# A change to a kernel

A Trainium2 kernel in raw Bass. Each change is traced through the code before it is run; then its result is given, and at the end why.

## The inputs

The reference program's inputs, by name, type and shape:

~~~text
x: float32 [2, 128, 256]
ctx_1024: float32 [2, 2048, 128]
mask_BxS2_bf1: bool [2, 2048]
L0_xattn_Wq: float32 [256, 2048]
L0_xattn_Wk: float32 [128, 1024]
L0_xattn_Wv: float32 [128, 1024]
L0_xattn_Wo: float32 [2048, 256]
L0_attn_w_q: float32 [256, 2048]
L0_attn_w_kv: float32 [256, 1024]
L0_attn_w_dense: float32 [2048, 256]
L0_ffn_gate_w: float32 [256, 16]
L0_ffn_expert_bias: float32 [16]
L0_ffn_shared_gate_w: float32 [256, 128]
L0_ffn_shared_up_w: float32 [256, 128]
L0_ffn_shared_down_w: float32 [128, 256]
L0_ffn_experts_gate_up: float32 [16, 256, 256]
L0_ffn_experts_down: float32 [16, 128, 256]
~~~

## The kernel

This version passes the check below. Parts that the changes do not touch are left out, as marked.

~~~python
from contextlib import ExitStack
import concourse.bass as bass
from concourse import mybir
ALU = mybir.AluOpType
ACT = mybir.ActivationFunctionType
AX = mybir.AxisListType
F32 = mybir.dt.float32
F32R = mybir.dt.float32r
U8 = mybir.dt.uint8
P = 128
NEG = -1e38
EPS = 1e-5
def after(eng, sem, value):
    if not isinstance(value, int) or value > 0:
        eng.wait_ge(sem, value)
def perceiver_layer(nc, x, ctx_tokens, key_mask, xq_w, xk_w, xv_w, xo_w, sq_w, skv_w, sd_w,
                    gate_w, expert_bias, sh_gate_w, sh_up_w, sh_down_w, ex_gu_w, ex_down_w, out):
    B, T, H = x.shape
    _, KEYS, VIS = ctx_tokens.shape
    assert B == 2 and T == P and VIS == P and H == 2 * P
    HB = H // P
    XH = xq_w.shape[1] // P
    G = xk_w.shape[1] // P
    J = XH // G
    NBLK = KEYS // P
    CH = 512
    NCH = KEYS // CH
    SCALE = float(P) ** -0.5
    SH = sq_w.shape[1] // P
    R = skv_w.shape[1] // (2 * P)
    HR = SH // R
    E = gate_w.shape[1]
    F = ex_down_w.shape[1]
    RING = 4
    assert J == 2 and NCH == 4 and HR == 4 and F == P and E % RING == 0
    SPU = J * NCH
    STEPS = 2 * SPU
    LAG_T = SPU + 2
    LAG_A = LAG_T + 2
    NT = G * STEPS
    PTR = 4
# ... lines 42 to 52 left out
    with ExitStack() as stack:
        def sb(name, shape, dt=F32):
            return stack.enter_context(nc.sbuf_tensor(name, shape, dt))
        def sem(name):
            return stack.enter_context(nc.semaphore(name))
# ... lines 58 to 63 left out
        causal = sb("causal", [P, P])
# ... lines 65 to 112 left out
        wq2_hi, wq2_lo = parts_hi[:, 0:1024], parts_lo[:, 0:1024]
        wkv2_hi, wkv2_lo = parts_hi[:, 1024:1536], parts_lo[:, 1024:1536]
# ... lines 115 to 121 left out
        q2T = work[:, 0:1024].rearrange("p (h t) -> p h t", h=HR)
        k2T = work[:, 1024:1280]
        v2 = work[:, 1280:1536].rearrange("p (b d) -> p b d", b=B)
        p2 = work[:, 1536:2560].rearrange("p (b h k) -> p b h k", b=B, h=HR)
        p2T = work[:, 2560:3584].rearrange("p (b n) -> p b n", b=B)
        nm2 = work[:, 4608:4616].rearrange("p (b h) -> p b h", b=B)
# ... lines 128 to 131 left out
        bank = [stack.enter_context(nc.psum_tensor(f"bank{i}", [P, CH], F32)) for i in range(8)]
        S_BANK, PT_BANK, O_BANK = bank[0:2], bank[2:4], bank[4:6]
        WQK_BANK, QYO_BANK = bank[6], bank[7]
# ... lines 135 to 141 left out
        xnT_psum, xnT_hi_ready, xnT_ready = sem("xnT_psum"), sem("xnT_hi_ready"), sem("xnT_ready")
# ... lines 143 to 149 left out
        qk_psum, qk_hi_ready, qk_lo_ready = sem("qk_psum"), sem("qk_hi_ready"), sem("qk_lo_ready")
        scores, masked, negmax_ready, exps = sem("scores"), sem("masked"), sem("negmax_ready"), sem("exps")
        pT_psum, pT_hi_ready, pT_lo_ready = sem("pT_psum"), sem("pT_hi_ready"), sem("pT_lo_ready")
        av = sem("av")
        rden_step = sem("rden_step")
        oT_hi_ready, oT_ready, y_psum, yT_hi_ready, yT_ready, out_psum, added = (
            sem("oT_hi_ready"), sem("oT_ready"), sem("y_psum"), sem("yT_hi_ready"), sem("yT_ready"),
            sem("out_psum"), sem("added"))
        ld_wq2, ld_wkv2, ld_wd2 = sem("ld_wq2"), sem("ld_wkv2"), sem("ld_wd2")
        wq2_hi_ready, wkv2_hi_ready, wd2_hi_ready = sem("wq2_hi_ready"), sem("wkv2_hi_ready"), sem("wd2_hi_ready")
        wq2_ready, wkv2_ready, wd2_ready = sem("wq2_ready"), sem("wkv2_ready"), sem("wd2_ready")
        qa_psum, qb_psum, kv2_psum = sem("qa_psum"), sem("qb_psum"), sem("kv2_psum")
        qa_ready, qb_ready, k2_ready, v2_ready = sem("qa_ready"), sem("qb_ready"), sem("k2_ready"), sem("v2_ready")
        s2_psum, s2_masked, s2_negmax, s2_exps, s2_rden, s2_probs = (
            sem("s2_psum"), sem("s2_masked"), sem("s2_negmax"), sem("s2_exps"), sem("s2_rden"), sem("s2_probs"))
        p2T_psum, p2T_ready, c2_psum, c2_hi_ready, c2_ready, d2_psum, added2 = (
            sem("p2T_psum"), sem("p2T_ready"), sem("c2_psum"), sem("c2_hi_ready"), sem("c2_ready"),
            sem("d2_psum"), sem("added2"))
        ld_gate = sem("ld_gate")
        ld_gu = [sem(f"ld_gu{i}") for i in range(RING)]
        ld_dn = [sem(f"ld_dn{i}") for i in range(RING)]
        gate_split, gu_hi_ready, gu_ready = sem("gate_split"), sem("gu_hi_ready"), sem("gu_ready")
        logits, gate_exp, route_step = sem("logits"), sem("gate_exp"), sem("route_step")
        gu_psum, silu_ready, h_ready, down_psum, added3 = (
            sem("gu_psum"), sem("silu_ready"), sem("h_ready"), sem("down_psum"), sem("added3"))
# ... lines 175 to 177 left out
        def _(sp):
            sp.dma_start(resid[:], x_v).then_inc(ld_x, 16)
            def load_q(g):
                after(sp, wq_ready, g)
                sp.dma_start(wq[:], xq_v[g]).then_inc(ld_wq, 16)
                after(sp, wkT_psum, g)
                sp.dma_start(wk[:], xk_v[g]).then_inc(ld_wk, 16)
            def load_o(g):
                after(sp, wo_ready, g)
                sp.dma_start(wv[:], xv_v[g]).then_inc(ld_wv, 16)
                sp.dma_start(wo[:], xo_v[g]).then_inc(ld_wo, 16)
            def load_mask(b):
                sp.dma_start(mask8[:, b, :], key_mask[b:b + 1, :].broadcast_to([P, KEYS])).then_inc(ld_mask[b], 16)
            load_q(0)
            load_mask(0)
# ... lines 193 to 205 left out
            def load_qkv(r):
                after(sp, wq2_ready, r)
                sp.dma_start(wq2.rearrange("p (k e) -> p k e", k=HB), sq_v[r]).then_inc(ld_wq2, 16)
                after(sp, wkv2_ready, r)
                for i in range(2):
                    sp.dma_start(wkv2.rearrange("p (k s e) -> p k s e", k=HB, s=2)[:, :, i, :],
                                 skv_v[r, i]).then_inc(ld_wkv2, 16)
            def load_d(r):
                after(sp, wd2_ready, r)
                sp.dma_start(wd2.rearrange("p (h n) -> p h n", h=HR), sd_v[r]).then_inc(ld_wd2, 16)
            load_qkv(0)
            load_d(0)
# ... lines 218 to 228 left out
            def load_expert(i, s):
                m = RING * i + s
                sp.wait_ge(gu_ready, m - RING + 1)
                sp.dma_start(ring_gu[:, s], exgu_v[m - 1]).then_inc(ld_gu[s], 16)
                sp.wait_ge(down_psum, m - RING + 1)
                sp.dma_start(ring_dn[:, s, :], ex_down_w[m - 1]).then_inc(ld_dn[s], 16)
# ... lines 235 to 243 left out
        def _(pool):
            pool.memset(ident[:], 0.0).then_inc(consts, 1)
            pool.memset(causal[:], 0.0).then_inc(consts, 1)
            pool.memset(minus_half[:], -0.5).then_inc(consts, 1)
            pool.iota(rank[:, 0, :], [[-1, E]], base=E, channel_multiplier=0,
# ... lines 249 to 256 left out
            def power(b, n):
                pool.wait_ge(ln_stat, 3 * (B * n + b + 1))
                pool.tensor_tensor(rstd[:, b], var_eps[:, b], minus_half[:], ALU.pow).then_inc(ln_pow, 1)
            def rest(dst, src, hi, ready):
                pool.tensor_tensor(dst, src, hi.bitcast(F32), ALU.subtract).then_inc(ready, 1)
            def split_wq(g):
                flat = "p k e -> p (k e)"
                after(pool, q_psum, g)
                pool.wait_ge(ld_wq, 16 * (g + 1))
                pool.tensor_tensor(wq_hi[:].rearrange(flat), wq[:].rearrange(flat), ones[:],
                                   ALU.mult).then_inc(wq_hi_ready, 1)
                pool.wait_ge(wq_hi_ready, g + 1)
                rest(wq_lo[:].rearrange(flat), wq[:].rearrange(flat), wq_hi[:].rearrange(flat), wq_ready)
            def split_o(g):
                after(pool, out_psum, 2 * g)
                pool.wait_ge(ld_wv, 16 * (g + 1))
                pool.tensor_tensor(wv_hi[:], wv[:], ones[:, 0:P], ALU.mult).then_inc(wv_hi_ready, 1)
                pool.wait_ge(ld_wo, 16 * (g + 1))
                pool.tensor_tensor(wo_hi[:], wo[:], ones[:].rearrange("p (j n) -> p j n", j=J),
                                   ALU.mult).then_inc(wo_hi_ready, 1)
                pool.wait_ge(wv_hi_ready, g + 1)
                rest(wv_lo[:], wv[:], wv_hi[:], wv_ready)
                pool.wait_ge(wo_hi_ready, g + 1)
                rest(wo_lo[:], wo[:], wo_hi[:], wo_ready)
            def ctx_rest(b):
                pool.wait_ge(ctx_hi_ready, b + 1)
                rest(ctx_lo[:, b].rearrange("p i d -> p (i d)"), ctx_raw[:, b * KEYS:(b + 1) * KEYS],
                     ctx_hi[:, b].rearrange("p i d -> p (i d)"), ctx_lo_ready)
# ... lines 285 to 300 left out
            def split_qkv(r):
                pool.wait_ge(wq2_hi_ready, r + 1)
                rest(wq2_lo, wq2, wq2_hi, wq2_ready)
                pool.wait_ge(wkv2_hi_ready, r + 1)
                rest(wkv2_lo, wkv2, wkv2_hi, wkv2_ready)
            def split_d(r):
                pool.wait_ge(wd2_hi_ready, r + 1)
                rest(wd2_lo, wd2, wd2_hi, wd2_ready)
            def normalise(r):
                for b in range(B):
                    pool.wait_ge(s2_rden, 2 * r + b + 1)
                    pool.tensor_tensor(p2[:, b], p2[:, b], rd2[:, b].unsqueeze(2).broadcast_to([P, HR, P]),
                                       ALU.mult).then_inc(s2_probs, 1)
# ... lines 314 to 327 left out
            def split_expert(i, s):
                pool.wait_ge(gu_hi_ready, RING * i + s + 1)
                rest(gu_lo[:, s], ring_gu[:, s].rearrange("p k f -> p (k f)"), gu_hi[:, s], gu_ready)
# ... lines 331 to 341 left out
        def _(pe):
            def product(dst, w, x, start, stop):
                pe.matmul(dst, w[1], x[0], start=start, stop=False)
                pe.matmul(dst, w[0], x[1], start=False, stop=False)
                return pe.matmul(dst, w[0], x[0], start=False, stop=stop)
            def ctx_chunk(c):
                b, k = divmod(c, NCH)
                pe.wait_ge(ld_ctx[c], 16)
                if c == 0:
                    pe.wait_ge(consts, 6)
                if c >= 4:
                    pe.wait_ge(ctxT_lo_ready, c - 3)
                for i in range(4):
                    blk = b * NBLK + 4 * k + i
                    last = pe.transpose(bank[2 + c % 4][:, i * P:(i + 1) * P], ctx_raw[:, blk * P:(blk + 1) * P], ident[:])
                last.then_inc(ctxT_psum, 1)
            def xn_transpose(b, n, dst):
                pe.wait_ge(xn_ready, B * n + b + 1)
                for k in range(HB):
                    last = pe.transpose(dst[:, k * P:(k + 1) * P], xn[:, b, k * P:(k + 1) * P], ident[:])
                last.then_inc(xnT_psum, 1)
            def wk_transpose(g):
                pe.wait_ge(ld_wk, 16 * (g + 1))
                after(pe, qk_lo_ready, 2 * g)
                pe.transpose(WQK_BANK[:, 0:P], wk[:], ident[:]).then_inc(wkT_psum, 1)
            def q_project(g, j):
                if j == 0:
                    pe.wait_ge(wq_ready, g + 1)
                for k in range(HB):
                    cols = slice(j * P, (j + 1) * P)
                    last = product(QYO_BANK[:].rearrange("p (b j t) -> p j b t", b=B, j=J)[:, j],
                                   (wq_hi[:, k, cols], wq_lo[:, k, cols]),
                                   [v[:, k, :].rearrange("p (b t) -> p b t", b=B) for v in (xnT_hi, xnT_lo)],
                                   k == 0, k == HB - 1)
                if j == J - 1:
                    last.then_inc(q_psum, 1)
            def q_fold(g):
                pe.wait_ge(wkT_ready, g + 1)
                pe.wait_ge(q_ready, g + 1)
                product(WQK_BANK[:], (wkT_hi[:], wkT_lo[:]), (qT_hi[:], qT_lo[:]), True, True).then_inc(qk_psum, 1)
            def step(g, n, scores_on, trans_on, av_on, fold_on, out_on):
                N = STEPS * g + n
                if scores_on:
# ... lines 385 to 392 left out
                    pe.matmul(S_BANK[n % 2][:], qk_hi[:, b, j], ctxT_hi[:, b, keys],
                              start=False, stop=True).then_inc(scores, 1)
                if trans_on:
                    t = N - LAG_T
                    p, b = (n - LAG_T) % SPU, (n - LAG_T) // SPU % 2
                    if p in (0, SPU // 2):
                        pe.wait_ge(exps, 4 * (2 * g + (n - LAG_T) // SPU) + (3 if p == 0 else 4))
                    after(pe, pT_lo_ready, t - 1)
                    for i in range(2):
                        for j in range(J):
                            at = (i * J + j) * P
                            last = pe.transpose(PT_BANK[n % 2][:, at:at + P],
                                                probs[:, b, j, (2 * p + i) * P:(2 * p + i + 1) * P], ident[:])
                    last.then_inc(pT_psum, 1)
                if out_on and n in (5, 13):
                    u = 2 * (g - 1) + n // SPU
# ... lines 409 to 417 left out
                if out_on and n in (6, 14):
# ... lines 419 to 422 left out
                    for j in range(J):
                        rows = slice(j * T, (j + 1) * T)
                        last = product(QYO_BANK[:, j * H:(j + 1) * H], (yT_hi[:, rows], yT_lo[:, rows]),
                                       (wo_hi[:, j], wo_lo[:, j]), True, True)
                    last.then_inc(out_psum, 1)
                if av_on:
                    a = N - LAG_A
# ... lines 430 to 432 left out
                    for i in range(2):
# ... lines 434 to 437 left out
                        last = pe.matmul(dst, ctx_hi[:, b, blk], pT_hi[:, s, cols], start=False, stop=(blk == NBLK - 1))
                    last.then_inc(av, 1)
                if fold_on and n == 8:
                    wk_transpose(g + 1)
# ... lines 442 to 451 left out
            ctx_chunk(1)
            pe.wait_ge(xnT_ready, B)
            q_project(0, 0)
            q_project(0, 1)
# ... lines 456 to 458 left out
            for n in range(STEPS):
                if n % SPU < NCH:
                    pe.wait_ge(ctxT_lo_ready, n // SPU * NCH + n % SPU + 1)
                if n == LAG_A:
                    pe.wait_ge(ctx_lo_ready, 1)
                step(0, n, True, n >= LAG_T, n >= LAG_A, True, False)
                if n < NCH:
                    ctx_chunk(NCH + n)
            pe.wait_ge(ctx_lo_ready, B)
            with pe.Fori(1, G - 1) as g:
                for n in range(STEPS):
                    step(g, n, True, True, True, True, True)
            for n in range(STEPS):
                step(G - 1, n, True, True, True, False, True)
            for n in range(STEPS):
                step(G, n, False, n < LAG_T, n < LAG_A, False, True)
                if n == LAG_T:
                    xn_transpose(0, 1, WQK_BANK)
            pe.wait_ge(xnT_ready, B + 1)
            xn_transpose(1, 1, WQK_BANK)
            QA, QB, KV, D_BANK = bank[0], bank[1], bank[2], bank[7]
            SC, PC = bank[3:5], bank[5:7]
            XT = [(xnT_hi[:, k, :], xnT_lo[:, k, :]) for k in range(HB)]
            def queries2(r):
                pe.wait_ge(wq2_ready, r + 1)
                for dst, first, done in ((QA, 0, qa_psum), (QB, 2, qb_psum)):
                    for h in range(2):
                        for k in range(HB):
                            at = (k * HR + first + h) * P
                            last = product(dst[:, h * B * T:(h + 1) * B * T],
                                           (wq2_hi[:, at:at + P], wq2_lo[:, at:at + P]), XT[k],
                                           k == 0, k == HB - 1)
                    last.then_inc(done, 1)
            def keys_values2(r):
                pe.wait_ge(wkv2_ready, r + 1)
                after(pe, v2_ready, r)
                for k in range(HB):
                    at = 2 * k * P
                    product(KV[:, 0:B * T], (wkv2_hi[:, at:at + P], wkv2_lo[:, at:at + P]), XT[k],
                            k == 0, k == HB - 1)
                for b in range(B):
                    for k in range(HB):
                        at, rows = (2 * k + 1) * P, slice(b * T, (b + 1) * T)
                        last = product(KV[:, (B + b) * P:(B + b + 1) * P],
                                       (xnT_hi[:, k, rows], xnT_lo[:, k, rows]),
                                       (wkv2_hi[:, at:at + P], wkv2_lo[:, at:at + P]), k == 0, k == HB - 1)
                last.then_inc(kv2_psum, 1)
            def attend2(r):
                pe.wait_ge(v2_ready, r + 1)
                for b in range(B):
                    pe.wait_ge(p2T_ready, 2 * r + b + 1)
                    pe.matmul(PC[b][:], v2[:, b], p2T[:, b], start=True, stop=True).then_inc(c2_psum, 1)
            def dense2(r):
                pe.wait_ge(wd2_ready, r + 1)
                for b in range(B):
                    pe.wait_ge(c2_ready, 2 * r + b + 1)
                    for h in range(HR):
                        cols = slice(h * P, (h + 1) * P)
                        mm = product(D_BANK[:, b * H:(b + 1) * H], (c2_hi[:, b, cols], c2_lo[:, b, cols]),
                                     (wd2_hi[:, h * H:(h + 1) * H], wd2_lo[:, h * H:(h + 1) * H]),
                                     h == 0, h == HR - 1)
                mm.then_inc(d2_psum, 1)
            def group2(r, before, behind):
                pe.wait_ge(qa_ready, r + 1)
                pe.wait_ge(qb_ready, r + 1)
                pe.wait_ge(k2_ready, r + 1)
                for b in range(B):
                    for h in range(HR):
                        mm = pe.matmul(SC[b][:, h * P:(h + 1) * P], q2T[:, h, b * T:(b + 1) * T],
                                       k2T[:, b * T:(b + 1) * T], start=True, stop=True)
                    mm.then_inc(s2_psum, 1)
                if before:
                    attend2(r - 1)
                if behind:
                    queries2(r + 1)
                if before:
                    dense2(r - 1)
                if behind:
                    keys_values2(r + 1)
                for b in range(B):
                    pe.wait_ge(s2_probs, 2 * r + b + 1)
                    for h in range(HR):
                        mm = pe.transpose(PC[b][:, h * P:(h + 1) * P], p2[:, b, h], ident[:])
                    mm.then_inc(p2T_psum, 1)
            pe.wait_ge(xnT_ready, 2 * B)
            queries2(0)
            keys_values2(0)
            group2(0, False, True)
            with pe.Fori(1, R - 1) as r:
                group2(r, True, True)
            group2(R - 1, True, False)
            attend2(R - 1)
            dense2(R - 1)
            GU, DWN = bank[0:2], bank[3:5]
            for b in range(B):
                xn_transpose(b, 2, (bank[2], bank[5])[b])
            pe.wait_ge(xnT_ready, 3 * B)
            def gate_up(i, s):
                m = RING * i + s
                pe.wait_ge(gu_ready, m + 1)
                after(pe, h_ready, m - 1)
                for half in range(2):
                    for k in range(HB):
                        at = (2 * k + half) * F
                        mm = product(GU[s % 2][:, half * B * T:(half + 1) * B * T],
                                     (gu_hi[:, s, at:at + F], gu_lo[:, s, at:at + F]), XT[k], k == 0, k == HB - 1)
                mm.then_inc(gu_psum, 1)
            def down(i, s):
                m = RING * i + s
                pe.wait_ge(ld_dn[s], 16 * (i + 1))
                pe.wait_ge(h_ready, m + 1)
                after(pe, added3, B * (m - 1))
                for b in range(B):
                    mm = pe.matmul(DWN[s % 2][:, b * H:(b + 1) * H], hT[:, s % 2, b * T:(b + 1) * T],
                                   ring_dn[:, s, :], start=True, stop=True)
                mm.then_inc(down_psum, 1)
            gate_up(0, 0)
            pe.wait_ge(gate_split, 2)
            for b in range(B):
                rows = slice(b * T, (b + 1) * T)
                for k in range(HB):
                    for n, (xv, wv_) in enumerate(((xnT_lo, gatew_lo), (xnT_lo, gatew_hi),
                                                   (xnT_hi, gatew_lo), (xnT_hi, gatew_hi))):
                        mm = pe.matmul(bank[6][:, b * E:(b + 1) * E], xv[:, k, rows], wv_[:, k, :],
                                       start=(k == 0 and n == 0), stop=(k == HB - 1 and n == 3))
            mm.then_inc(logits, 1)
            for s in range(1, RING):
                gate_up(0, s)
# ... lines 587 to 598 left out
        def _(act):
# ... lines 600 to 603 left out
            def ctx_chunk(c):
                b, k = divmod(c, NCH)
                act.wait_ge(ctxT_psum, c + 1)
                act.activation(ctxT_hi[:, b, k * CH:(k + 1) * CH], bank[2 + c % 4][:], ACT.Copy).then_inc(ctxT_hi_ready, 1)
            def xnT_copy(b, n, src):
                act.wait_ge(xnT_psum, B * n + b + 1)
                act.activation(xnT_hi[:, :, b * T:(b + 1) * T], src[:, 0:HB * P].rearrange("p (k t) -> p k t", k=HB),
                               ACT.Copy).then_inc(xnT_hi_ready, 1)
            def wkT_copy(g):
                act.wait_ge(wkT_psum, g + 1)
                act.activation(wkT_hi[:], WQK_BANK[:, 0:P], ACT.Copy).then_inc(wkT_hi_ready, 1)
            def q_copy(g):
                act.wait_ge(q_psum, g + 1)
                act.activation(qT_hi[:], QYO_BANK[:], ACT.Copy).then_inc(q_hi_ready, 1)
            def fold_copy(g, b):
                if b == 0:
                    act.wait_ge(qk_psum, g + 1)
                else:
                    act.wait_ge(qk_lo_ready, 2 * g + 1)
                after(act, scores, STEPS * (g - 1) + SPU * (b + 1))
                act.activation(qk_hi[:, b].rearrange("p j t -> p (j t)"), WQK_BANK[:, b * J * T:(b + 1) * J * T],
                               ACT.Copy).then_inc(qk_hi_ready, 1)
            def exp_half(g, du, j, half):
                u = 2 * g + du
                b = du % 2
                if half == 0:
                    act.wait_ge(negmax_ready, 2 * u + j + 1)
                part = probs[:, b, j, half * (KEYS // 2):(half + 1) * (KEYS // 2)]
                act.activation(part, part, ACT.Exp, bias=negmax[:, b, j:j + 1], scale=SCALE,
                               accum_out=den[:, b, j, half:half + 1]).then_inc(exps, 1)
            EXPS = {1: (-1, 1, 0), 3: (-1, 1, 1), 5: (0, 0, 0), 7: (0, 0, 1),
                    9: (0, 1, 0), 11: (0, 1, 1), 13: (1, 0, 0), 15: (1, 0, 1)}
            def step(g, n, exp_on, trans_on, fold_on, fold2_on, out_on):
                t = STEPS * g + n - LAG_T
                if out_on and n in (4, 12):
                    u = 2 * (g - 1) + n // SPU
                    act.wait_ge(av, SPU * (u + 1))
                    act.activation(oT_hi[:], O_BANK[n // SPU][:, 0:J * T], ACT.Copy).then_inc(oT_hi_ready, 1)
                if out_on and n in (5, 13):
                    u = 2 * (g - 1) + n // SPU
                    act.wait_ge(y_psum, u + 1)
                    act.activation(yT_hi[:], QYO_BANK[:, 0:J * T], ACT.Copy).then_inc(yT_hi_ready, 1)
                if exp_on and n in EXPS:
                    exp_half(g, *EXPS[n])
                if trans_on:
                    after(act, av, t - PTR + 1)
                    act.wait_ge(pT_psum, t + 1)
                    act.activation(pT_hi[:, (n - LAG_T) % PTR], PT_BANK[n % 2][:], ACT.Copy).then_inc(pT_hi_ready, 1)
                if fold2_on and n == 0:
                    fold_copy(g, 1)
                if fold_on and n == 9:
                    wkT_copy(g + 1)
                if fold_on and n == 10:
                    q_copy(g + 1)
                if fold_on and n == 13:
                    fold_copy(g + 1, 0)
# ... lines 660 to 672 left out
                    if n == 1:
                        act.wait_ge(ld_mask[1], 16)
                        act.activation(mask_bias[:, 1].rearrange("p (i q) -> p i q", i=NBLK),
                                       mask8[:, 1].rearrange("p (q i) -> p i q", i=NBLK), ACT.Copy,
                                       bias=NEG, scale=-NEG).then_inc(mask1_ready, 1)
                else:
                    step(0, n, n >= 5, n >= LAG_T, True, True, False)
            with act.Fori(1, G - 1) as g:
                for n in range(STEPS):
                    step(g, n, True, True, True, True, True)
            for n in range(STEPS):
                step(G - 1, n, True, True, False, True, True)
            for n in range(STEPS):
                step(G, n, n < 5, n < LAG_T, False, False, True)
                if n == LAG_T:
                    xnT_copy(0, 1, WQK_BANK)
            xnT_copy(1, 1, WQK_BANK)
            QA, KV, PC = bank[0], bank[2], bank[5:7]
            def copy_qk(r):
                after(act, s2_psum, 2 * r)
                act.wait_ge(qa_psum, r + 1)
                act.activation(q2T[:, 0:2].rearrange("p h t -> p (h t)"), QA[:], ACT.Copy).then_inc(qa_ready, 1)
                act.wait_ge(kv2_psum, r + 1)
                act.activation(k2T, KV[:, 0:B * T], ACT.Copy).then_inc(k2_ready, 1)
            def exps2(r, b):
                act.wait_ge(s2_negmax, 2 * r + b + 1)
                for h in range(HR):
                    act.activation(p2[:, b, h], p2[:, b, h], ACT.Exp, bias=nm2[:, b, h:h + 1],
                                   accum_out=ds2[:, b, h:h + 1]).then_inc(s2_exps, 1)
            def copy_c(r):
                for b in range(B):
                    act.wait_ge(c2_psum, 2 * r + b + 1)
                    act.activation(c2_hi[:, b], PC[b][:], ACT.Copy).then_inc(c2_hi_ready, 1)
            def group2(r, before, behind):
                exps2(r, 0)
                if before:
                    copy_c(r - 1)
                exps2(r, 1)
                if behind:
                    copy_qk(r + 1)
                for b in range(B):
                    act.wait_ge(p2T_psum, 2 * r + b + 1)
                    act.activation(p2T[:, b], PC[b][:], ACT.Copy).then_inc(p2T_ready, 1)
            copy_qk(0)
            group2(0, False, True)
            with act.Fori(1, R - 1) as r:
                group2(r, True, True)
            group2(R - 1, True, False)
            copy_c(R - 1)
            GU = bank[0:2]
            for b in range(B):
                xnT_copy(b, 2, (bank[2], bank[5])[b])
            act.wait_ge(logits, 1)
            act.activation(route[:, 0].rearrange("p b e -> p (b e)"), bank[6][:, 0:B * E], ACT.Exp,
                           scale=-1.0).then_inc(gate_exp, 1)
            def silu(m, s):
                after(act, h_ready, m - 1)
                act.wait_ge(gu_psum, m + 1)
                act.activation(sg[:, s % 2], GU[s % 2][:, 0:B * T], ACT.Silu).then_inc(silu_ready, 1)
# ... lines 732 to 738 left out
        def _(dve):
            def norm_stats(b, n):
                o = 3 * (B * n + b)
                dve.bn_stats(stats[:, b, :], resid[:, b, :]).then_inc(ln_stat, 1)
                dve.wait_ge(ln_stat, o + 1)
                dve.bn_aggr(meanvar[:, b, :], stats[:, b, :]).then_inc(ln_stat, 1)
                dve.wait_ge(ln_stat, o + 2)
                dve.tensor_scalar(var_eps[:, b], meanvar[:, b, 1:2], EPS, None, ALU.add).then_inc(ln_stat, 1)
            def norm_apply(b, n):
                dve.wait_ge(ln_pow, B * n + b + 1)
                after(dve, xnT_psum, B * (n - 1) + b + 1)
                dve.tensor_scalar(xn[:, b, :], resid[:, b, :], meanvar[:, b, 0:1], rstd[:, b],
                                  ALU.subtract, ALU.mult).then_inc(xn_ready, 1)
            def xnT_rest(b, n, src):
                dve.wait_ge(xnT_hi_ready, B * n + b + 1)
                dve.tensor_tensor(xnT_lo[:, :, b * T:(b + 1) * T], src[:, 0:HB * P].rearrange("p (k t) -> p k t", k=HB),
                                  xnT_hi[:, :, b * T:(b + 1) * T].bitcast(F32), ALU.subtract).then_inc(xnT_ready, 1)
            def ctx_chunk(c):
                b, k = divmod(c, NCH)
                dve.wait_ge(ctxT_hi_ready, c + 1)
                cols = slice(k * CH, (k + 1) * CH)
                dve.tensor_tensor(ctxT_lo[:, b, cols], bank[2 + c % 4][:], ctxT_hi[:, b, cols].bitcast(F32),
                                  ALU.subtract).then_inc(ctxT_lo_ready, 1)
            def ctx_round(b):
                for k in range(NCH):
                    dve.wait_ge(ld_ctx[b * NCH + k], 16)
                dve.tensor_copy(ctx_hi[:, b].rearrange("p i d -> p (i d)"),
                                ctx_raw[:, b * KEYS:(b + 1) * KEYS]).then_inc(ctx_hi_ready, 1)
            def fold_rest(g, b):
                dve.wait_ge(qk_hi_ready, 2 * g + b + 1)
                dve.tensor_tensor(qk_lo[:, b].rearrange("p j t -> p (j t)"), WQK_BANK[:, b * J * T:(b + 1) * J * T],
                                  qk_hi[:, b].bitcast(F32).rearrange("p j t -> p (j t)"),
                                  ALU.subtract).then_inc(qk_lo_ready, 1)
            def rest_of(lo, src, hi, hi_ready, count, ready):
                dve.wait_ge(hi_ready, count + 1)
                dve.tensor_tensor(lo[:], src[:, 0:lo.shape[1]], hi[:].bitcast(F32), ALU.subtract).then_inc(ready, 1)
            def wkT_rest(g):
                rest_of(wkT_lo, WQK_BANK, wkT_hi, wkT_hi_ready, g, wkT_ready)
            def q_rest(g):
                rest_of(qT_lo, QYO_BANK, qT_hi, q_hi_ready, g, q_ready)
            def denominators(g, du):
                u, b = 2 * g + du, du % 2
                dve.wait_ge(exps, 4 * u + 4)
                dve.tensor_tensor(dsum[:, b], den[:, b, :, 0], den[:, b, :, 1], ALU.add).then_inc(rden_step, 1)
                dve.wait_ge(rden_step, 3 * u + 1)
                dve.reciprocal(dsum[:, b], dsum[:, b]).then_inc(rden_step, 1)
                dve.wait_ge(rden_step, 3 * u + 2)
                dve.scalar_tensor_tensor(rden[:, b], rmax[:, b, :, NCH - 1], NEG / 2, dsum[:, b],
                                         ALU.is_gt, ALU.mult).then_inc(rden_step, 1)
            def step(g, n, scores_on, trans_on, fold_on, fold2_on, rden_on, out_on):
                N = STEPS * g + n
                t = N - 1 - LAG_T
                if scores_on:
                    b, j, k = n // SPU, n % SPU // NCH, n % NCH
                    dve.wait_ge(scores, N + 1)
                    after(dve, masked, N)
                if trans_on:
                    dve.wait_ge(pT_hi_ready, t + 1)
                    dve.tensor_tensor(pT_lo[:, (n - 1 - LAG_T) % PTR], PT_BANK[(n - 1) % 2][:],
                                      pT_hi[:, (n - 1 - LAG_T) % PTR].bitcast(F32),
                                      ALU.subtract).then_inc(pT_lo_ready, 1)
                if scores_on:
                    keys = slice(k * CH, (k + 1) * CH)
                    dve.tensor_tensor_reduce(out=probs[:, b, j, keys], in0=S_BANK[n % 2][:], in1=mask_bias[:, b, keys],
                                             scale=1.0, scalar=(NEG if k == 0 else rmax[:, b, j, k - 1:k]),
                                             op0=ALU.add, op1=ALU.max,
                                             accum_out=rmax[:, b, j, k:k + 1]).then_inc(masked, 1)
                    if k == NCH - 1:
                        dve.wait_ge(masked, N + 1)
                        dve.tensor_scalar(negmax[:, b, j:j + 1], rmax[:, b, j, k:k + 1], -SCALE, None,
                                          ALU.mult).then_inc(negmax_ready, 1)
                if fold2_on and n == 1:
                    fold_rest(g, 1)
                if fold_on and n == 14:
                    fold_rest(g + 1, 0)
                if fold_on and n == 9:
                    wkT_rest(g + 1)
                if fold_on and n == 11:
                    q_rest(g + 1)
                if out_on and n in (4, 12):
                    u = 2 * (g - 1) + n // SPU
                    rest_of(oT_lo, O_BANK[n // SPU], oT_hi, oT_hi_ready, u, oT_ready)
                if out_on and n in (5, 13):
                    u = 2 * (g - 1) + n // SPU
                    rest_of(yT_lo, QYO_BANK, yT_hi, yT_hi_ready, u, yT_ready)
                if rden_on and n == 5:
                    denominators(g, -1)
                if rden_on and n == 13:
                    denominators(g, 0)
                if out_on and n in (6, 14):
                    b = n // SPU
                    u = 2 * (g - 1) + b
                    dve.wait_ge(out_psum, u + 1)
                    for j in range(J):
                        if j:
                            dve.wait_ge(added, 2 * u + 1)
                        dve.scalar_tensor_tensor(resid[:, b, :], QYO_BANK[:, j * H:(j + 1) * H], rden[:, b, j:j + 1],
                                                 resid[:, b, :], ALU.mult, ALU.add).then_inc(added, 1)
            def round_to(hi, raw, ready):
                dve.tensor_copy(hi, raw).then_inc(ready, 1)
            def round_q(r):
                after(dve, qb_psum, r)
                dve.wait_ge(ld_wq2, 16 * (r + 1))
                round_to(wq2_hi, wq2, wq2_hi_ready)
            def round_kv(r):
                after(dve, kv2_psum, r)
                dve.wait_ge(ld_wkv2, 32 * (r + 1))
                round_to(wkv2_hi, wkv2, wkv2_hi_ready)
            def round_d(r):
                after(dve, d2_psum, r)
                dve.wait_ge(ld_wd2, 16 * (r + 1))
                round_to(wd2_hi, wd2, wd2_hi_ready)
# ... lines 851 to 880 left out
            for n in range(STEPS):
                step(G, n, False, n <= LAG_T, False, False, n == 5, True)
                if n == 0:
                    dve.wait_ge(scores, NT)
                    round_q(0)
                if n == 2:
                    round_kv(0)
                if n == 3:
                    round_d(0)
                if n in (7, 15):
                    b = n // SPU
                    dve.wait_ge(added, 2 * (2 * (G - 1) + b + 1))
                    norm_stats(b, 1)
                if n in (8, 15):
                    norm_apply(n // SPU - (n == 8), 1)
                if n == LAG_T:
                    xnT_rest(0, 1, WQK_BANK)
            xnT_rest(1, 1, WQK_BANK)
            QB, KV, D_BANK = bank[1], bank[2], bank[7]
            SC, PC = bank[3:5], bank[5:7]
            def copy_qb(r):
                after(dve, s2_psum, 2 * r)
                dve.wait_ge(qb_psum, r + 1)
                dve.tensor_copy(q2T[:, 2:4].rearrange("p h t -> p (h t)"), QB[:]).then_inc(qb_ready, 1)
            def copy_v(r):
                after(dve, c2_psum, 2 * r)
                dve.wait_ge(k2_ready, r + 1)
                dve.tensor_copy(v2.rearrange("p b d -> p (b d)"), KV[:, B * P:2 * B * P]).then_inc(v2_ready, 1)
            def rest_c(r):
                for b in range(B):
                    dve.wait_ge(c2_hi_ready, 2 * r + b + 1)
                    dve.tensor_tensor(c2_lo[:, b], PC[b][:], c2_hi[:, b].bitcast(F32),
                                      ALU.subtract).then_inc(c2_ready, 1)
            def add2(r):
                dve.wait_ge(d2_psum, r + 1)
                rows = resid[:].rearrange("p b n -> p (b n)")
                dve.tensor_tensor(rows, D_BANK[:], rows, ALU.add).then_inc(added2, 1)
            def group2(r, before, behind, split):
                for b in range(B):
                    dve.wait_ge(s2_psum, 2 * r + b + 1)
                    dve.scalar_tensor_tensor(p2[:, b], SC[b][:].rearrange("p (h k) -> p h k", h=HR), SCALE,
                                             causal[:].unsqueeze(1).broadcast_to([P, HR, P]),
                                             ALU.mult, ALU.add).then_inc(s2_masked, 1)
                    dve.wait_ge(s2_masked, 2 * r + b + 1)
                    dve.tensor_reduce(nm2[:, b], p2[:, b], AX.X, ALU.max, negate=True).then_inc(s2_negmax, 1)
                copy_v(r)
                if before:
                    rest_c(r - 1)
                for b in range(B):
                    dve.wait_ge(s2_exps, HR * (2 * r + b + 1))
                    dve.reciprocal(rd2[:, b], ds2[:, b]).then_inc(s2_rden, 1)
                if split:
                    round_q(r + 2)
                if before:
                    add2(r - 1)
                if behind:
                    copy_qb(r + 1)
                if split:
                    round_kv(r + 2)
                if before:
                    round_d(r)
            copy_qb(0)
            round_q(1)
            round_kv(1)
            group2(0, False, True, True)
            with dve.Fori(1, R - 2) as r:
                group2(r, True, True, True)
            group2(R - 2, True, True, False)
            group2(R - 1, True, False, False)
            rest_c(R - 1)
            GU, DWN = bank[0:2], bank[3:5]
            def round_expert(m, s, fill):
                after(dve, gu_psum, m - RING + 1)
                dve.wait_ge(ld_gu[s], fill)
                dve.tensor_copy(gu_hi[:, s], ring_gu[:, s].rearrange("p k f -> p (k f)")).then_inc(gu_hi_ready, 1)
# ... lines 956 to 971 left out
            def wide(v):
                return v.broadcast_to([P, B, E])
            flow = [0]
            def chained(ins):
                flow[0] += 1
                ins.then_inc(route_step, 1)
                dve.wait_ge(route_step, flow[0])
# ... lines 979 to 997 left out
            def gated(m, s):
                after(dve, down_psum, m - 1)
                dve.wait_ge(silu_ready, m + 1)
                dve.tensor_tensor(hT[:, s % 2], GU[s % 2][:, B * T:2 * B * T], sg[:, s % 2],
                                  ALU.mult).then_inc(h_ready, 1)
            def add_expert(m, s):
                dve.wait_ge(down_psum, m + 1)
                for b in range(B):
                    dve.wait_ge(added3, B * (m - 1) + b + 1)
                    dve.scalar_tensor_tensor(resid[:, b, :], DWN[s % 2][:, b * H:(b + 1) * H],
                                             comb[:, b, bass.ds(m - 1, 1)], resid[:, b, :],
                                             ALU.mult, ALU.add).then_inc(added3, 1)
            def unit(i, s, rounds):
                m = RING * i + s
                gated(m, s)
                add_expert(m - 1, (s - 1) % RING)
                if rounds:
                    t = (s + 3) % RING
                    ahead = i + (s + 3) // RING
                    round_expert(m + 3, t, 16 * ahead + (32 if t == 0 else 16))
# ... lines 1018 to 1021 left out
            for b in range(B):
                dve.tensor_tensor(resid[:, b, :], DWN[0][:, b * H:(b + 1) * H], resid[:, b, :],
                                  ALU.add).then_inc(added3, 1)
            round_expert(4, 0, 48)
            for s in range(2, RING):
# ... lines 1027 to 1035 left out
_INS = ['x', 'ctx_1024', 'mask_BxS2_bf1', 'L0_xattn_Wq', 'L0_xattn_Wk', 'L0_xattn_Wv', 'L0_xattn_Wo',
# ... lines 1037 to 1039 left out
_OUTS = [((2, 128, 256), 'float32')]
def kernel(**inputs):
# ... lines 1042 to 1047 left out
    for name in _INS:
        a = _np.ascontiguousarray(inputs[name])
        arrays[f"in_{name}_dram"] = a
        args.append(nc.dram_tensor(f"in_{name}_dram", a.shape, _mybir.dt.from_np(a.dtype), kind="ExternalInput").ap())
    for i, (shape, dtype) in enumerate(_OUTS):
        dt = _mybir.dt.from_np(_np.dtype(dtype))
        args.append(nc.dram_tensor(f"out_{i}_dram", shape, dt, kind="ExternalOutput").ap())
# ... lines 1055 to 1059 left out
~~~

## The check

Each version is built for the chip and then run in the instruction-level simulator with its race detector on. The run must end, and the outputs must be finite and agree with the reference within bounds. A version can fail by a data race, a semaphore race, a deadlock, NaN or inf, wrong values, a read of memory that it has not written, or a refusal by the build. The simulator fills memory that was never written with NaN and refuses most reads of bytes that still belong to an earlier tile.

## Change 1, to the kernel above

~~~diff
--- before.py
+++ after.py
@@ -159,6 +159,8 @@
         wq2_hi_ready, wkv2_hi_ready, wd2_hi_ready = sem("wq2_hi_ready"), sem("wkv2_hi_ready"), sem("wd2_hi_ready")
         wq2_ready, wkv2_ready, wd2_ready = sem("wq2_ready"), sem("wkv2_ready"), sem("wd2_ready")
         qa_psum, qb_psum, kv2_psum = sem("qa_psum"), sem("qb_psum"), sem("kv2_psum")
+        first_q, first_kv, first_qk_ready, first_qb_ready = (
+            sem("first_q"), sem("first_kv"), sem("first_qk_ready"), sem("first_qb_ready"))
         qa_ready, qb_ready, k2_ready, v2_ready = sem("qa_ready"), sem("qb_ready"), sem("k2_ready"), sem("v2_ready")
         s2_psum, s2_masked, s2_negmax, s2_exps, s2_rden, s2_probs = (
             sem("s2_psum"), sem("s2_masked"), sem("s2_negmax"), sem("s2_exps"), sem("s2_rden"), sem("s2_probs"))
@@ -470,39 +472,38 @@
                     step(g, n, True, True, True, True, True)
             for n in range(STEPS):
                 step(G - 1, n, True, True, True, False, True)
-            for n in range(STEPS):
-                step(G, n, False, n < LAG_T, n < LAG_A, False, True)
-                if n == LAG_T:
-                    xn_transpose(0, 1, WQK_BANK)
-            pe.wait_ge(xnT_ready, B + 1)
-            xn_transpose(1, 1, WQK_BANK)
             QA, QB, KV, D_BANK = bank[0], bank[1], bank[2], bank[7]
             SC, PC = bank[3:5], bank[5:7]
             XT = [(xnT_hi[:, k, :], xnT_lo[:, k, :]) for k in range(HB)]
-            def queries2(r):
+            def queries2(r, cols, a_done, b_done):
                 pe.wait_ge(wq2_ready, r + 1)
-                for dst, first, done in ((QA, 0, qa_psum), (QB, 2, qb_psum)):
+                for dst, first, done in ((QA, 0, a_done), (QB, 2, b_done)):
                     for h in range(2):
                         for k in range(HB):
                             at = (k * HR + first + h) * P
-                            last = product(dst[:, h * B * T:(h + 1) * B * T],
-                                           (wq2_hi[:, at:at + P], wq2_lo[:, at:at + P]), XT[k],
-                                           k == 0, k == HB - 1)
+                            last = product(dst[:, h * B * T + cols.start:h * B * T + cols.stop],
+                                           (wq2_hi[:, at:at + P], wq2_lo[:, at:at + P]),
+                                           [v[:, cols] for v in XT[k]], k == 0, k == HB - 1)
                     last.then_inc(done, 1)
-            def keys_values2(r):
+            def keys_values2(r, cols, done):
                 pe.wait_ge(wkv2_ready, r + 1)
                 after(pe, v2_ready, r)
                 for k in range(HB):
                     at = 2 * k * P
-                    product(KV[:, 0:B * T], (wkv2_hi[:, at:at + P], wkv2_lo[:, at:at + P]), XT[k],
-                            k == 0, k == HB - 1)
-                for b in range(B):
+                    product(KV[:, cols], (wkv2_hi[:, at:at + P], wkv2_lo[:, at:at + P]),
+                            [v[:, cols] for v in XT[k]], k == 0, k == HB - 1)
+                for b in range(cols.start // T, cols.stop // T):
                     for k in range(HB):
                         at, rows = (2 * k + 1) * P, slice(b * T, (b + 1) * T)
                         last = product(KV[:, (B + b) * P:(B + b + 1) * P],
                                        (xnT_hi[:, k, rows], xnT_lo[:, k, rows]),
                                        (wkv2_hi[:, at:at + P], wkv2_lo[:, at:at + P]), k == 0, k == HB - 1)
-                last.then_inc(kv2_psum, 1)
+                last.then_inc(done, 1)
+            def scores2(r, b):
+                for h in range(HR):
+                    mm = pe.matmul(SC[b][:, h * P:(h + 1) * P], q2T[:, h, b * T:(b + 1) * T],
+                                   k2T[:, b * T:(b + 1) * T], start=True, stop=True)
+                mm.then_inc(s2_psum, 1)
             def attend2(r):
                 pe.wait_ge(v2_ready, r + 1)
                 for b in range(B):
@@ -522,27 +523,39 @@
                 pe.wait_ge(qa_ready, r + 1)
                 pe.wait_ge(qb_ready, r + 1)
                 pe.wait_ge(k2_ready, r + 1)
-                for b in range(B):
-                    for h in range(HR):
-                        mm = pe.matmul(SC[b][:, h * P:(h + 1) * P], q2T[:, h, b * T:(b + 1) * T],
-                                       k2T[:, b * T:(b + 1) * T], start=True, stop=True)
-                    mm.then_inc(s2_psum, 1)
+                for b in range(0 if before else 1, B):
+                    scores2(r, b)
                 if before:
                     attend2(r - 1)
                 if behind:
-                    queries2(r + 1)
+                    queries2(r + 1, both, qa_psum, qb_psum)
                 if before:
                     dense2(r - 1)
                 if behind:
-                    keys_values2(r + 1)
+                    keys_values2(r + 1, both, kv2_psum)
                 for b in range(B):
                     pe.wait_ge(s2_probs, 2 * r + b + 1)
                     for h in range(HR):
                         mm = pe.transpose(PC[b][:, h * P:(h + 1) * P], p2[:, b, h], ident[:])
                     mm.then_inc(p2T_psum, 1)
             pe.wait_ge(xnT_ready, 2 * B)
-            queries2(0)
-            keys_values2(0)
+            both, of = slice(0, B * T), [slice(b * T, (b + 1) * T) for b in range(B)]
+            for n in range(STEPS):
+                step(G, n, False, n < LAG_T, n < LAG_A, False, True)
+                if n == LAG_T:
+                    xn_transpose(0, 1, WQK_BANK)
+                if n == LAG_A - 1:
+                    pe.wait_ge(masked, NT)
+                    pe.wait_ge(xnT_ready, B + 1)
+                    queries2(0, of[0], first_q, first_q)
+                    keys_values2(0, of[0], first_kv)
+            pe.wait_ge(first_qk_ready, 2)
+            pe.wait_ge(first_qb_ready, 1)
+            scores2(0, 0)
+            xn_transpose(1, 1, WQK_BANK)
+            pe.wait_ge(xnT_ready, 2 * B)
+            queries2(0, of[1], qa_psum, qb_psum)
+            keys_values2(0, of[1], kv2_psum)
             group2(0, False, True)
             with pe.Fori(1, R - 1) as r:
                 group2(r, True, True)
@@ -682,18 +695,21 @@
                     step(g, n, True, True, True, True, True)
             for n in range(STEPS):
                 step(G - 1, n, True, True, False, True, True)
-            for n in range(STEPS):
-                step(G, n, n < 5, n < LAG_T, False, False, True)
-                if n == LAG_T:
-                    xnT_copy(0, 1, WQK_BANK)
-            xnT_copy(1, 1, WQK_BANK)
             QA, KV, PC = bank[0], bank[2], bank[5:7]
+            def q_half(cols):
+                return QA[:].rearrange("p (h t) -> p h t", h=2)[:, :, cols]
             def copy_qk(r):
                 after(act, s2_psum, 2 * r)
                 act.wait_ge(qa_psum, r + 1)
                 act.activation(q2T[:, 0:2].rearrange("p h t -> p (h t)"), QA[:], ACT.Copy).then_inc(qa_ready, 1)
                 act.wait_ge(kv2_psum, r + 1)
                 act.activation(k2T, KV[:, 0:B * T], ACT.Copy).then_inc(k2_ready, 1)
+            def first_copy(b, q_done, kv_done, q_ready_, k_ready):
+                cols = slice(b * T, (b + 1) * T)
+                act.wait_ge(q_done, 1)
+                act.activation(q2T[:, 0:2, cols], q_half(cols), ACT.Copy).then_inc(q_ready_, 1)
+                act.wait_ge(kv_done, 1)
+                act.activation(k2T[:, cols], KV[:, cols], ACT.Copy).then_inc(k_ready, 1)
             def exps2(r, b):
                 act.wait_ge(s2_negmax, 2 * r + b + 1)
                 for h in range(HR):
@@ -704,7 +720,8 @@
                     act.wait_ge(c2_psum, 2 * r + b + 1)
                     act.activation(c2_hi[:, b], PC[b][:], ACT.Copy).then_inc(c2_hi_ready, 1)
             def group2(r, before, behind):
-                exps2(r, 0)
+                if before:
+                    exps2(r, 0)
                 if before:
                     copy_c(r - 1)
                 exps2(r, 1)
@@ -713,7 +730,15 @@
                 for b in range(B):
                     act.wait_ge(p2T_psum, 2 * r + b + 1)
                     act.activation(p2T[:, b], PC[b][:], ACT.Copy).then_inc(p2T_ready, 1)
-            copy_qk(0)
+            for n in range(STEPS):
+                step(G, n, n < 5, n < LAG_T, False, False, True)
+                if n == LAG_T:
+                    xnT_copy(0, 1, WQK_BANK)
+                if n == LAG_A:
+                    first_copy(0, first_q, first_kv, first_qk_ready, first_qk_ready)
+            xnT_copy(1, 1, WQK_BANK)
+            exps2(0, 0)
+            first_copy(1, qa_psum, kv2_psum, qa_ready, k2_ready)
             group2(0, False, True)
             with act.Fori(1, R - 1) as r:
                 group2(r, True, True)
@@ -834,6 +859,21 @@
                             dve.wait_ge(added, 2 * u + 1)
                         dve.scalar_tensor_tensor(resid[:, b, :], QYO_BANK[:, j * H:(j + 1) * H], rden[:, b, j:j + 1],
                                                  resid[:, b, :], ALU.mult, ALU.add).then_inc(added, 1)
+            QB, KV, D_BANK = bank[1], bank[2], bank[7]
+            SC, PC = bank[3:5], bank[5:7]
+            def first_qb(b, done, count, ready):
+                cols = slice(b * T, (b + 1) * T)
+                dve.wait_ge(done, count)
+                dve.tensor_copy(q2T[:, 2:4, cols],
+                                QB[:].rearrange("p (h t) -> p h t", h=2)[:, :, cols]).then_inc(ready, 1)
+            def scale2(r, b):
+                dve.wait_ge(s2_psum, 2 * r + b + 1)
+                dve.scalar_tensor_tensor(p2[:, b], SC[b][:].rearrange("p (h k) -> p h k", h=HR), SCALE,
+                                         causal[:].unsqueeze(1).broadcast_to([P, HR, P]),
+                                         ALU.mult, ALU.add).then_inc(s2_masked, 1)
+            def max2(r, b):
+                dve.wait_ge(s2_masked, 2 * r + b + 1)
+                dve.tensor_reduce(nm2[:, b], p2[:, b], AX.X, ALU.max, negate=True).then_inc(s2_negmax, 1)
             def round_to(hi, raw, ready):
                 dve.tensor_copy(hi, raw).then_inc(ready, 1)
             def round_q(r):
@@ -891,13 +931,17 @@
                     b = n // SPU
                     dve.wait_ge(added, 2 * (2 * (G - 1) + b + 1))
                     norm_stats(b, 1)
-                if n in (8, 15):
-                    norm_apply(n // SPU - (n == 8), 1)
+                if n == 8:
+                    norm_apply(0, 1)
                 if n == LAG_T:
                     xnT_rest(0, 1, WQK_BANK)
+                if n == LAG_A:
+                    first_qb(0, first_q, 2, first_qb_ready)
+            scale2(0, 0)
+            norm_apply(1, 1)
+            max2(0, 0)
             xnT_rest(1, 1, WQK_BANK)
-            QB, KV, D_BANK = bank[1], bank[2], bank[7]
-            SC, PC = bank[3:5], bank[5:7]
+            first_qb(1, qb_psum, 1, qb_ready)
             def copy_qb(r):
                 after(dve, s2_psum, 2 * r)
                 dve.wait_ge(qb_psum, r + 1)
@@ -916,13 +960,9 @@
                 rows = resid[:].rearrange("p b n -> p (b n)")
                 dve.tensor_tensor(rows, D_BANK[:], rows, ALU.add).then_inc(added2, 1)
             def group2(r, before, behind, split):
-                for b in range(B):
-                    dve.wait_ge(s2_psum, 2 * r + b + 1)
-                    dve.scalar_tensor_tensor(p2[:, b], SC[b][:].rearrange("p (h k) -> p h k", h=HR), SCALE,
-                                             causal[:].unsqueeze(1).broadcast_to([P, HR, P]),
-                                             ALU.mult, ALU.add).then_inc(s2_masked, 1)
-                    dve.wait_ge(s2_masked, 2 * r + b + 1)
-                    dve.tensor_reduce(nm2[:, b], p2[:, b], AX.X, ALU.max, negate=True).then_inc(s2_negmax, 1)
+                for b in range(0 if before else 1, B):
+                    scale2(r, b)
+                    max2(r, b)
                 copy_v(r)
                 if before:
                     rest_c(r - 1)
@@ -939,7 +979,6 @@
                     round_kv(r + 2)
                 if before:
                     round_d(r)
-            copy_qb(0)
             round_q(1)
             round_kv(1)
             group2(0, False, True, True)
~~~

### Trace

1. The hunks in order.
- Semaphores: adds `first_q`, `first_kv`, `first_qk_ready`, `first_qb_ready`.
- PE, first hunk: removes the last cross-attention loop `for n in range(STEPS): step(G, ...)` and `xn_transpose(1, 1, WQK_BANK)` from their place; gives `queries2` and `keys_values2` a column range and semaphore arguments (banks 0, 1, 2); adds `scores2` (banks 3, 4).
- PE, second hunk: `group2` skips batch 0 scores when `before` is false; the loop comes back lower down, with batch 0's projections at n == LAG_A - 1, and `scores2(0, 0)` after it.
- ACT: its tail loop moves below the definitions; `first_copy` replaces `copy_qk(0)`; `exps2(0, 0)` leaves `group2(0)`.
- DVE: `first_qb`, `scale2`, `max2` are added; `norm_apply(1, 1)` moves out of the loop; `copy_qb(0)` goes.

2. Constants: J = 2, NCH = 4, so SPU = 8, STEPS = 16, LAG_T = 10, LAG_A = 12. B = 2, T = 128. The tail loop runs n = 0..15. The transpose of batch 0 for norm 1 is at n = 10, the first projections at n = 11, and the ACT and DVE copies of them at n = 12.

3. Operand shapes. With `of[0]` = 0:128, `dst[:, h * B * T + cols.start:h * B * T + cols.stop]` is columns 0:128 for h = 0 and 256:384 for h = 1. The moving operand `v[:, cols]` has 128 columns, so sizes agree. With `of[1]` the columns are 128:256 and 384:512. `q_half(cols)` views QA as (h = 2, t = 256) and takes 128 of t, which matches `q2T[:, 0:2, cols]`. All remain PSUM reads by ACT and DVE into SBUF, which is legal. The value blocks go to `(B + b) * P`, that is 256:384 and 384:512. Nothing is refused here.

4. Are `both` and `of` bound before use? `group2` reads `both` only when called, and the assignment precedes the first call. `pe.wait_ge(masked, NT)` uses NT = G * STEPS, the total of score steps. DVE increments `masked` once per score step, and its last score step is in the loop for G - 1, before this point. That wait can be met, and it covers DVE's reads of the score banks 0 and 1.

5. Now the order of PE's own waits, as the text leaves them. The second PE hunk has an unmarked context line directly under the body of `group2`:
`pe.wait_ge(xnT_ready, 2 * B)`
Below it the diff deletes `queries2(0)` and `keys_values2(0)` and adds `both, of = ...` and then the tail loop. So this wait survives, and now stands ahead of the loop. In the old text the loop and `xn_transpose(1, 1, WQK_BANK)` stood above it. Everything between the loop for G - 1 and this wait is now definitions and Python assignments, which emit nothing. PE therefore meets, right after `step(G - 1, 15, ...)`, a wait for `xnT_ready` >= 4.

6. Question: can `xnT_ready` be 4 there? Only `xnT_rest` passes this semaphore as its increment in the printed text: `ALU.subtract).then_inc(xnT_ready, 1)`, one per (b, n). For n = 0 there are two, so the value is 2; PE's printed prologue wait `pe.wait_ge(xnT_ready, B)` agrees. The third comes from `xnT_rest(0, 1, WQK_BANK)`, on DVE at n == LAG_T. It first waits `dve.wait_ge(xnT_hi_ready, B * n + b + 1)`, that is 3. ACT raises that to 3 in `xnT_copy(0, 1, WQK_BANK)`, behind `act.wait_ge(xnT_psum, B * n + b + 1)`, that is 3. `xnT_psum` is raised by PE's `xn_transpose`, whose third call is `xn_transpose(0, 1, WQK_BANK)` at n = 10 of the tail loop, below the wait of step 5.

7. So the ring is: PE waits `xnT_ready` >= 4; DVE needs `xnT_hi_ready` >= 3; ACT needs `xnT_psum` >= 3; PE would give it only after its wait. Each engine runs its own instruction stream, as the Trainium skill's architecture page says, and a wait in PE's stream stands before all that comes after it. The fourth increment is farther still: `xn_transpose(1, 1, WQK_BANK)` comes after the loop.

8. Could an unseen line feed the count? PE lines 442 to 451, 456 to 458 and DVE lines 851 to 880 are left out. The old tail waits `B + 1` after the n = 1 transpose of batch 0, then 2 * B after batch 1's, and later `3 * B` for norm 2. These fit one increment per transpose and a value of 2 before the tail. An earlier value of 4 would also need xn of norm 1, which depends on `dve.wait_ge(added, 2 * (2 * (G - 1) + b + 1))`: for b = 0 that requires `out_psum` of unit 2(G - 1), which PE issues at n = 6 of the same blocked loop. The data itself cannot exist earlier.

9. What the other engines do at that point. DVE in its tail loop stops no later than n = 6 at `dve.wait_ge(out_psum, u + 1)` with u = 2(G - 1), since PE issues that product at n = 6 of the tail. ACT likewise cannot get past its `pT_psum` waits of the tail's trans steps. No engine can release PE.

10. Remaining places, briefly. The second `pe.wait_ge(xnT_ready, 2 * B)`, before `queries2(0, of[1], ...)`, is placed rightly, after batch 1's transpose.
The `first_q` count: two increments, one per bank. ACT waits for 1, DVE for 2; both come from PE, QA first, and the PE page states that matmuls complete in program order, so ACT's 1 means QA.
`first_qk_ready` 2 is ACT's two copies; `first_qb_ready` 1 is DVE's.
Bank 3 for `scores2(0, 0)` is a PT_BANK; its last reader is DVE's `pT_lo` subtraction, and DVE's `first_qb` at n = 12 follows that subtraction in its stream. PE waits `first_qb_ready` before writing, and VectorE is a strict FIFO queue.
`max2(0, 0)` waits `s2_masked` >= 1, given by `scale2(0, 0)`.
In `q2T`, batch 0 and batch 1 columns are disjoint. These close, but execution does not reach them.

11. Forecast. One fault decides: the leftover wait for `xnT_ready` >= 4 sits ahead of the PE instructions on which values 3 and 4 depend. It holds on every schedule, and it comes before any new access to a bank or buffer takes place. The run should stop with PE, ACT and DVE waiting on each other.

Verdict before the run: it deadlocks (chance of passing: 2 in 100).

### Result

The version deadlocked.

~~~text
DeadlockException: Deadlock detected!
simulate(): machine quiescent with 30 timeline(s) still parked — deadlock:
  core 0 I-119: parked on SemWait { wait: SyncWait { sync_type: semaphore, id: 167, ant_name: Some("wkv2_ready"), wait_mode: sem_ge_imm, wait_value: Some(1), wait_reg: None }, receive_overhead_ns: 0 }
  core 0 I-1332: parked on SemWait { wait: SyncWait { sync_type: semaphore, id: 123, ant_name: Some("xnT_ready"), wait_mode: sem_ge_imm, wait_value: Some(4), wait_reg: None }, receive_overhead_ns: 12 }
  core 0 I-2396: parked on SemWait { wait: SyncWait { sync_type: semaphore, id: 148, ant_name: Some("pT_psum"), wait_mode: sem_ge_imm, wait_value: Some(119), wait_reg: None }, receive_overhead_ns: 8 }
  core 0 I-3084: parked on SemWait { wait: SyncWait { sync_type: semaphore, id: 149, ant_name: Some("pT_hi_ready"), wait_mode: sem_ge_imm, wait_value: Some(119), wait_reg: None }, receive_overhead_ns: 7 }
[cut]
~~~

## Trying a fix

Steps 5 to 7 found it: I-1332, parked on `xnT_ready` >= 4, is PE's leftover wait. I-2396 (`pT_psum` 119) and I-3084 (`pT_hi_ready` 119) are ACT and DVE starved behind it. The cut message also shows SP's `wkv2_ready` wait. The repair removes the early wait only.

~~~diff
--- before.py
+++ after.py
@@ -539,5 +539,4 @@
                         mm = pe.transpose(PC[b][:, h * P:(h + 1) * P], p2[:, b, h], ident[:])
                     mm.then_inc(p2T_psum, 1)
-            pe.wait_ge(xnT_ready, 2 * B)
             both, of = slice(0, B * T), [slice(b * T, (b + 1) * T) for b in range(B)]
             for n in range(STEPS):
~~~

PE can now issue the tail's transposes. Batch 0's projections still wait for `xnT_ready` >= 3, batch 1's for 4, both after their transposes. The new risk is what the deadlock hid: at n = 11 PE needs `wq2_ready` and `wkv2_ready`, while Pool's order is unprinted. Should Pool take batch 1's `power` before `split_qkv(0)`, a second ring would form. An alias of `work` is a smaller risk; the printed counts close, so a pass is likely. Chance of passing: 82 in 100.

The patched version passed the check.

The pass confirms that the early wait alone stopped this version, and that the later waits order the split projections in the simulator; the patched version was not run on a chip. The patch cures the fault and gives up no part of the change. The try's ring through Pool and its alias of `work` were guesses at left-out lines; the run met neither.

## Why change 1 failed

An increment never comes if the wait that needs it stands, in one engine's stream, ahead of an instruction on which that increment depends. The rule comes from the code, with the architecture page's separate instruction stream per engine. In the starting kernel `pe.wait_ge(xnT_ready, 2 * B)` stood after both norm-1 `xn_transpose` calls, and that order protected it. A chip would hang too (not run).

The trace in hindsight. Step 5 found the stranded wait, and steps 6 and 7 closed the ring; the run bears them out. Step 8 rested partly on left-out PE and DVE lines for the count of 2, and said so; the deadlock supports it. Step 9 bounded DVE at n = 6; the parked counts of 119 give G = 8, because PE has issued 16 * G - 10 = 118 increments of `pT_psum` before the tail, and they place DVE at n = 1, within that bound, and ACT at n = 0. Step 10's checks of the new copies and of bank 3 are borne out by the pass of the patched version, only as far as the simulator goes.

To carry over. When instructions on which a semaphore's increments depend, directly or through other engines, are moved down an engine's stream, list every wait that they pass and check that its count can be reached without anything that now stands below it in that stream.
